# A change to a kernel

A Trainium2 kernel in raw Bass. Each change is traced through the code before it is run; then its result is given, and at the end why.

## The kernel

This version passes the check below. Lines that stand in the diff are not repeated here, as marked.

~~~python
from contextlib import ExitStack
import concourse.bass as bass
from concourse import mybir
F32 = mybir.dt.float32
BF16 = mybir.dt.bfloat16
U32 = mybir.dt.uint32
ALU = mybir.AluOpType
ACT = mybir.ActivationFunctionType
AX_X = mybir.AxisListType.X
PATCH = 16
TOPK = 2
# ... lines 12 to 31 stand in the diff
        def sem(name):
            return ctx.enter_context(nc.semaphore(name))
        def bc(ap, shape):
            return ap.to_broadcast(shape)
        xk = sb("xk", [P, HALVES, CH, HT])
        tokwb_sb = sb("tokwb_sb", [P, CH * D + 1])
# ... lines 38 to 76 stand in the diff
        e_sb = sb("e_sb", [TT, HALVES, NT, TT])
        ssum = sb("ssum", [TT, HALVES, NT])
        srec = sb("srec", [TT, HALVES, NT])
        vs = sb("vs", [TT, HALVES, NT, D])
        sq = sb("sq", [TT, HALVES, 3, NT, D])
        var = sb("var", [TT, HALVES, 3, NT])
        lnv = sb("lnv", [TT, HALVES, 3, NT])
        rstd = sb("rstd", [TT, HALVES, 3, NT])
# ... lines 85 to 91 stand in the diff
        gw = sb("gw", [TT, HALVES, NT, TOPK])
        gden = sb("gden", [TT, HALVES, NT])
# ... lines 94 to 100 stand in the diff
        fin = sb("fin", [TT, HALVES, NT, D])
# ... lines 102 to 133 stand in the diff
        sq_ready = [sem(f"sq_ready{k}") for k in range(3)]
        var_ready = [sem(f"var_ready{k}") for k in range(3)]
# ... lines 136 to 149 stand in the diff
        @block.sync
        def _(sp):
            sp.dma_start(tokwb_sb[:, :], tokw).then_inc(tokw_in, 16)
# ... lines 153 to 168 stand in the diff
                act.wait_ge(h_psum, h + 1)
                nc.scalar.activation(hT[:, h, :], p_h[h], ACT.Identity, bias=tok_b).then_inc(h_ready, 1)
            def exps(h):
                act.wait_ge(smax_ready, h + 1)
                for t in range(NT):
                    nc.scalar.activation(e_sb[:, h, t, :], p_s[h][:, t, :], ACT.Exp, bias=nsmax[:, h, t:t + 1],
                                         accum_out=ssum[:, h, t:t + 1]).then_inc(e_ready, 1)
            def squares(h, k, src):
                nc.scalar.activation(sq[:, h, k, :, :], src, ACT.Square, scale=D ** -0.5).then_inc(sq_ready[k], 1)
            def inverse_deviation(h, k):
                act.wait_ge(var_ready[k], h + 1)
                nc.scalar.activation(lnv[:, h, k, :], var[:, h, k, :], ACT.Ln, bias=eps_t[:, :]).then_inc(ln_ready[k], 1)
                act.wait_ge(ln_ready[k], h + 1)
# ... lines 182 to 213 stand in the diff
            nc.scalar.activation(a2[:, :, :], bc(p_a.unsqueeze(1), [P, 2, D]), ACT.Copy, scale=SCALE).then_inc(a_ready, 1)
            act.wait_ge(tokw_in, 16)
# ... lines 216 to 247 stand in the diff
                dve.wait_ge(t_psum, h + 1)
                nc.vector.tensor_copy(tT[:, h, :], p_t[h]).then_inc(t_ready, 1)
            def softmax_max(h):
                dve.wait_ge(s_psum, h + 1)
                nc.vector.tensor_reduce(nsmax[:, h, :], p_s[h], AX_X, ALU.max, negate=True).then_inc(smax_ready, 1)
            def values(h):
                dve.wait_ge(e_ready, NT * (h + 1))
                nc.vector.reciprocal(srec[:, h, :], ssum[:, h, :]).then_inc(srec_ready, 1)
                dve.wait_ge(srec_ready, h + 1)
                dve.wait_ge(v_psum, h + 1)
                nc.vector.tensor_tensor(vs[:, h, :, :], p_v[h], bc(srec[:, h, :].unsqueeze(2), [TT, NT, D]),
                                        ALU.mult).then_inc(vs_ready, 1)
            def variance(h, k):
                dve.wait_ge(sq_ready[k], h + 1)
                nc.vector.tensor_reduce(var[:, h, k, :], sq[:, h, k, :, :], AX_X, ALU.add).then_inc(var_ready[k], 1)
            def norm1_out(h):
                dve.wait_ge(rstd_ready[0], h + 1)
                shape = [TT, NT, 2, D]
                nc.vector.tensor_tensor(y1d[:, h, :, :, :], bc(p_y[h].unsqueeze(2), shape),
                                        bc(rstd[:, h, 0, :].unsqueeze(2).unsqueeze(3), shape),
# ... lines 268 to 288 stand in the diff
                nc.vector.tensor_tensor(hot[:, h, :, :, :], bc(iota_e[:, :].unsqueeze(1).unsqueeze(1), shape),
                                        bc(topi[:, h, :, 0:TOPK].unsqueeze(3), shape),
                                        ALU.is_equal).then_inc(hot_ready, 1)
                dve.wait_ge(gden_ready, h + 1)
                nc.vector.reciprocal(gw[:, h, :, 0], gden[:, h, :]).then_inc(gw0_ready, 1)
                dve.wait_ge(gw0_ready, h + 1)
                nc.vector.tensor_tensor(gw[:, h, :, 1], gw[:, h, :, 1], gw[:, h, :, 0], ALU.mult).then_inc(gw_ready, 1)
                dve.wait_ge(gw_ready, h + 1)
                dve.wait_ge(hot_ready, h + 1)
                nc.vector.tensor_tensor(hot[:, h, :, :, :], hot[:, h, :, :, :],
                                        bc(gw[:, h, :, :].unsqueeze(3), shape), ALU.mult).then_inc(hotw_ready, 1)
# ... lines 300 to 315 stand in the diff
            def norm3_out(h):
# ... lines 317 to 398 stand in the diff
            variance(1, 2)
            norm3_out(1)
        @block.tensor
        def _(pe):
            def embed(h, j):
                pe.wait_ge(x_in[h][j], 16)
                for c in range(*X_PARTS[j]):
                    half = slice(D * (c % 2), D * (c % 2 + 1))
                    mm = nc.tensor.matmul(p_h[h][half, :], tokw_sb[:, c, :], xk[:, h, c, :],
                                          start=(c < 2), stop=(c >= CH - 2))
                if j == len(X_PARTS) - 1:
                    mm.then_inc(h_psum, 1)
            def mask_scores(h):
                nc.tensor.matmul(p_s[h], ident[:, :], bc(mask[:, :].unsqueeze(1), [TT, NT, TT]),
                                 start=True, stop=False, skip_group_check=True)
            def project(h):
                pe.wait_ge(h_ready, h + 1)
                nc.tensor.matmul(p_t[h], a2[:, :, :].rearrange("p a d -> p (a d)"), hT[:, h, :],
                                 start=True, stop=True).then_inc(t_psum, 1)
            def scores(h):
                pe.wait_ge(t_ready, h + 1)
                for t in range(NT):
                    cols = slice(TT * t, TT * (t + 1))
                    mm = nc.tensor.matmul(p_s[h][:, t, :], hT[:, h, cols], tT[:, h, cols],
                                          start=False, stop=True, skip_group_check=True)
                mm.then_inc(s_psum, 1)
            def value_rows(h):
                for t in range(NT):
                    mm = nc.tensor.matmul(p_v[h][:, t, :], hT[:, h, TT * t:TT * (t + 1)], wv2[:, :],
                                          start=True, stop=True)
# ... lines 429 to 435 stand in the diff
                for t in range(NT):
                    mm = nc.tensor.matmul(p_y[h][:, t, :], e_sb[:, h, t, :], vs[:, h, t, :],
                                          start=False, stop=True, skip_group_check=True)
                mm.then_inc(y_psum, 1)
            def y1_transpose(h):
                pe.wait_ge(y1_ready, h + 1)
                for t in range(NT):
# ... lines 443 to 568 stand in the diff
    import concourse.bacc as bacc
    from concourse.bass_utils import run_bass_kernel_spmd
    a = {k: np.asarray(v) for k, v in inputs.items()}
    x = a["x"]
    B, C, H, W = x.shape
    nh, nw = H // PATCH, W // PATCH
    D, K = a["L0_tok_W"].shape
    E, _, F = a["L0_ffn_w1"].shape
# ... lines 577 to 593 stand in the diff
    args = [nc.dram_tensor(k, v.shape, mybir.dt.from_np(v.dtype), kind="ExternalInput").ap()
            for k, v in arrays.items()]
    out = nc.dram_tensor("out", (B, nh * nw, D), F32, kind="ExternalOutput").ap()
    vit_tower(nc, *args, out)
    r = run_bass_kernel_spmd(nc, [arrays], core_ids=[0])
    return r.results[0]["out"]
~~~

## The check

Each version is built for the chip and then run in the instruction-level simulator with its race detector on. The run must end, and the outputs must be finite and agree with the reference within bounds. A version can fail by a data race, a semaphore race, a deadlock, NaN or inf, wrong values, a read of memory that it has not written, or a refusal by the build. The simulator fills memory that was never written with NaN and refuses most reads of bytes that still belong to an earlier tile.

## Change 1, to the kernel above

~~~diff
--- before.py
+++ after.py
@@ -12,20 +12,22 @@
 EPS = 1e-5
 MASKED = -1.0e10
 OTHER_IMAGE = -1.0e30
-FAR = 4096.0
 TABLES = "natural_log_exp_and_others"
 WARM = 8
-def vit_tower(nc: bass.Bass, x_kt, tokw, small, w1, w2b1, out):
+def vit_tower(nc: bass.Bass, x_kt, tokw, small, w1x, w2, out):
     P, HALVES, CH, HT = x_kt.shape
     D = small.shape[0]
-    PAIRS, F = w1.shape[1], w1.shape[2]
-    E = 2 * PAIRS
+    F, E = w2.shape[0], w2.shape[1] // D
+    PAIRS = E // 2
     N = out.shape[1]
     TT = 2 * N
     NT = HT // TT
     SCALE = float(D) ** -0.5
-    RING = 2
+    RING, GB = 2, 2
+    WG = 2
+    PG = PAIRS // WG
     assert P == 2 * D == F and NT * TT == HT and out.shape[0] * N == HALVES * HT and CH % 2 == 0
+    assert w1x.shape[0] == D + 1 and PG * F == 512
     with ExitStack() as ctx:
         def sb(name, shape, dt=F32):
             return ctx.enter_context(nc.sbuf_tensor(name, shape, dt))
@@ -38,39 +40,27 @@
         tokw_sb = tokwb_sb[:, 0:CH * D].rearrange("p (c d) -> p c d", c=CH)
         tok_b = tokwb_sb[:, CH * D:CH * D + 1]
         small_sb = sb("small_sb", [D, small.shape[1]])
-        w1_sb = sb("w1_sb", [P, PAIRS, F])
-        w2b1_sb = sb("w2b1_sb", [F, E * D + E])
-        w2_sb = w2b1_sb[:, 0:E * D].rearrange("f (e d) -> f e d", e=E)
-        b1_sb = w2b1_sb[:, E * D:E * D + E]
-        wq, wk, wv = (small_sb[:, D * k:D * (k + 1)] for k in range(3))
-        o = 3 * D
-        b2 = small_sb[0:E, o:o + D]
-        o += D
-        gate_w = small_sb[:, o:o + E]
-        o += E
-        gamma, beta = (small_sb[:, o + k:o + k + 1] for k in range(2))
-        gate_b = small_sb[0:E, o + 2:o + 3]
-        steps = sb("steps", [1, P])
-        minus = sb("minus", [1, P])
-        minus2 = sb("minus2", [1, P])
-        ones = sb("ones", [1, P])
-        first = sb("first", [1, TT])
-        second = sb("second", [1, TT])
-        first_far = sb("first_far", [1, TT])
-        second_far = sb("second_far", [1, TT])
+        w1x_sb = sb("w1x_sb", [D + 1, E * F + E])
+        w1x_v = w1x_sb[:, 0:E * F].rearrange("k (r p f) -> k r p f", r=2, p=PAIRS)
+        gatex = w1x_sb[:, E * F:E * F + E]
+        w2_sb = sb("w2_sb", [F, E, D])
+        wq, wk, wv, b2 = (small_sb[:, D * k:D * (k + 1)] for k in range(4))
+        gamma, beta = (small_sb[:, 4 * D + k:4 * D + k + 1] for k in range(2))
         ident = sb("ident", [TT, TT])
-        cen2 = sb("cen2", [P, D])
+        cc2 = sb("cc2", [P, 2, D])
+        cen2, cgc2 = cc2[:, 0, :], cc2[:, 1, :]
+        cenb = sb("cenb", [D + 1, D])
         mask = sb("mask", [TT, TT])
-        other = sb("other", [TT, TT])
         iota_e = sb("iota_e", [TT, E])
         eps_t = sb("eps_t", [TT, 1])
+        one_t = sb("one_t", [P, 1])
         zeros = sb("zeros", [P, 512], BF16)
         gcen = sb("gcen", [D, D])
         a2 = sb("a2", [P, 2, D])
         wv2 = sb("wv2", [P, D])
-        cgc2 = sb("cgc2", [P, D])
-        rows = sb("rows", [TT, D + E])
-        betac, gbias = rows[:, 0:D], rows[:, D:D + E]
+        betac = sb("betac", [TT, D])
+        gate_c = sb("gate_c", [D, E])
+        w1c = sb("w1c", [P, PAIRS, F])
         hT = sb("hT", [P, HALVES, HT])
         tT = sb("tT", [P, HALVES, HT])
         nsmax = sb("nsmax", [TT, HALVES, NT])
@@ -85,7 +75,6 @@
         y1d = sb("y1d", [TT, HALVES, NT, 2, D])
         yb = sb("yb", [TT, HALVES, NT, D])
         y1T = sb("y1T", [P, HALVES, HT])
-        lg = sb("lg", [TT, HALVES, NT, E])
         top = sb("top", [TT, HALVES, NT, 8])
         topi = sb("topi", [TT, HALVES, NT, 8], U32)
         gd = sb("gd", [TT, HALVES, NT])
@@ -94,7 +83,7 @@
         hot = sb("hot", [TT, HALVES, NT, TOPK, E])
         g = sb("g", [TT, HALVES, NT, E])
         gT = sb("gT", [E, HALVES, HT])
-        gb = sb("gb", [P, HALVES, E, HT])
+        xg = sb("xg", [P, HALVES, PAIRS, HT])
         hid = sb("hid", [F, HALVES, E, HT])
         moe = sb("moe", [P, HALVES, HT])
         y3 = sb("y3", [TT, HALVES, NT, D])
@@ -102,32 +91,29 @@
         banks = ctx.enter_context(nc.psum_tensor("banks", [P, 8, 512], F32))
         def tiles(bank, width):
             return banks[0:TT, bank, 0:NT * width].rearrange("p (t d) -> p t d", t=NT)
+        p_a, p_wv, p_cgc, p_betac = banks[:, 5, 0:D], banks[:, 6, 0:D], banks[:, 7, 0:D], banks[0:TT, 7, D:2 * D]
         p_h = [banks[:, b, 0:HT] for b in (0, 4)]
         p_t = [banks[:, b, 0:HT] for b in (1, 5)]
         p_s = [tiles(b, TT) for b in (2, 6)]
         p_v = [tiles(b, D) for b in (3, 7)]
-        p_y = [tiles(b, D) for b in (0, 4)]
-        p_yT = [banks[:, b, 0:HT] for b in (1, 5)]
-        p_lg = [tiles(b, E) for b in (2, 6)]
-        p_gT = [banks[0:E, b, 0:HT] for b in (5, 7)]
+        p_gate = banks[0:D, 1, 0:E]
+        p_w1 = [banks[:, b, :] for b in (2, 3)]
+        p_y = [tiles(b, D) for b in (0, 7)]
+        p_yT = [banks[:, b, 0:HT] for b in (1, 7)]
+        p_lg = [tiles(b, E) for b in (2, 7)]
+        p_gT = [banks[0:E, b, 0:HT] for b in (4, 7)]
+        p_gb = [banks[:, b, 0:HT] for b in (5, 6)]
         p_hid = banks[:, 0:4, 0:HT]
-        p_moe = [banks[:, b, 0:HT] for b in (5, 6)]
-        p_c = [tiles(b, D) for b in (4, 5)]
-        p_cg = [tiles(b, D) for b in (7, 4)]
-        p_a, p_wv, p_cgc = banks[:, 5, 0:D], banks[:, 6, 0:D], banks[:, 7, 0:D]
-        p_rows = banks[0:TT, 7, D:2 * D + E]
-        p_apart, p_iota = banks[0:TT, 6, D:D + TT], banks[0:TT, 6, D + TT:D + TT + E]
-        p_apart2 = banks[:, 6, D + TT + E:2 * D + TT + E]
+        p_moe = [banks[:, b, 0:HT] for b in (4, 7)]
+        p_cc = [tiles(b, 2 * D) for b in (4, 5)]
         X_PARTS = tuple((c, c + 2) for c in range(0, CH, 2))
         x_in = [[sem(f"x_in{h}{c}") for c in range(len(X_PARTS))] for h in range(HALVES)]
         tokw_in, small_in, w1_in, w2_in = (sem(n) for n in ("tokw_in", "small_in", "w1_in", "w2_in"))
-        zeros_ready, eps_ready = sem("zeros_ready"), sem("eps_ready")
-        steps_ready, rows_ready, apart_psum, other_ready = (
-            sem(n) for n in ("steps_ready", "rows_ready", "apart_psum", "other_ready"))
-        cen_ready, ident_ready, iota_ready, below_ready, mask_ready, gcen_ready = (
-            sem(n) for n in ("cen_ready", "ident_ready", "iota_ready", "below_ready", "mask_ready", "gcen_ready"))
-        a_psum, wv_psum, late_psum = sem("a_psum"), sem("wv_psum"), sem("late_psum")
-        a_ready, wv_ready, late_ready = sem("a_ready"), sem("wv_ready"), sem("late_ready")
+        zeros_ready, filled, consts, cenb_ready = (sem(n) for n in ("zeros_ready", "filled", "consts", "cenb_ready"))
+        gcen_ready, a_psum, wv_psum, cgc_psum = (sem(n) for n in ("gcen_ready", "a_psum", "wv_psum", "cgc_psum"))
+        a_ready, wv_ready, cgc_ready = sem("a_ready"), sem("wv_ready"), sem("cgc_ready")
+        gate_psum, gate_ready, w1_psum, w1_ready = (
+            sem(n) for n in ("gate_psum", "gate_ready", "w1_psum", "w1_ready"))
         h_psum, h_ready, t_psum, t_ready = sem("h_psum"), sem("h_ready"), sem("t_psum"), sem("t_ready")
         s_psum, smax_ready, e_ready, srec_ready = sem("s_psum"), sem("smax_ready"), sem("e_ready"), sem("srec_ready")
         v_psum, vs_ready, y_psum = sem("v_psum"), sem("vs_ready"), sem("y_psum")
@@ -136,14 +122,13 @@
         ln_ready = [sem(f"ln_ready{k}") for k in range(3)]
         rstd_ready = [sem(f"rstd_ready{k}") for k in range(3)]
         y1_ready, yb_ready, yT_psum, yT_ready = sem("y1_ready"), sem("yb_ready"), sem("yT_psum"), sem("yT_ready")
-        lg_psum, lg_ready, top_ready, topi_ready = sem("lg_psum"), sem("lg_ready"), sem("top_ready"), sem("topi_ready")
+        lg_psum, top_ready, topi_ready = sem("lg_psum"), sem("top_ready"), sem("topi_ready")
         gd_ready, ge_ready, gden_ready, gw0_ready, gw_ready = (
             sem(n) for n in ("gd_ready", "ge_ready", "gden_ready", "gw0_ready", "gw_ready"))
         hot_ready, hotw_ready, g_ready, gT_psum, gT_ready = (
             sem(n) for n in ("hot_ready", "hotw_ready", "g_ready", "gT_psum", "gT_ready"))
-        gb_in = [[sem(f"gb_in{h}_{e}") for e in range(E)] for h in range(HALVES)]
-        hid_psum, hid_relu, hid_ready = sem("hid_psum"), sem("hid_relu"), sem("hid_ready")
-        moe_psum, moe_ready, c_psum, cg_psum = sem("moe_psum"), sem("moe_ready"), sem("c_psum"), sem("cg_psum")
+        gb_psum, xg_ready, hid_psum, hid_ready = sem("gb_psum"), sem("xg_ready"), sem("hid_psum"), sem("hid_ready")
+        moe_psum, moe_ready, cc_psum = sem("moe_psum"), sem("moe_ready"), sem("cc_psum")
         y3_ready, fin_ready, out_done = sem("y3_ready"), sem("fin_ready"), sem("out_done")
         out_v = out.rearrange("b n d -> (b n) d").rearrange("(h t p) d -> h p t d", h=HALVES, t=NT)
         block = ctx.enter_context(nc.Block())
@@ -153,16 +138,40 @@
             for h in range(HALVES):
                 for j, (c0, c1) in enumerate(X_PARTS):
                     sp.dma_start(xk[:, h, c0:c1, :], x_kt[:, h, c0:c1, :]).then_inc(x_in[h][j], 16)
-            sp.dma_start(w1_sb[:, :, :], w1).then_inc(w1_in, 16)
-            sp.dma_start(w2b1_sb[:, :], w2b1).then_inc(w2_in, 16)
-            for h in range(HALVES):
-                sp.wait_ge(gT_ready, h + 1)
-                for e in range(E):
-                    sp.dma_start(gb[:, h, e, :], bc(gT[e:e + 1, h, :].unsqueeze(1), [1, P, HT])).then_inc(gb_in[h][e], 16)
+            sp.dma_start(w1x_sb[:, :], w1x).then_inc(w1_in, 16)
+            sp.dma_start(w2_sb[:, :, :].rearrange("f e d -> f (e d)"), w2).then_inc(w2_in, 16)
             for h in range(HALVES):
                 sp.wait_ge(fin_ready, h + 1)
                 sp.dma_start(out_v[h], fin[:, h, :, :]).then_inc(out_done, 16)
             sp.wait_ge(out_done, 16 * HALVES)
+        @block.gpsimd
+        def _(pool):
+            nc.gpsimd.memset(cen2, -1.0 / D).then_inc(filled, 1)
+            nc.gpsimd.memset(ident[:, :], 0.0).then_inc(filled, 1)
+            nc.gpsimd.memset(mask[:, :], 0.0).then_inc(filled, 1)
+            nc.gpsimd.memset(cenb[:, :], -1.0 / D).then_inc(filled, 1)
+            nc.gpsimd.memset(eps_t[:, :], EPS).then_inc(consts, 1)
+            nc.gpsimd.memset(one_t[:, :], 1.0).then_inc(consts, 1)
+            nc.gpsimd.iota(iota_e[:, :], pattern=[[1, E]], base=0, channel_multiplier=0,
+                           allow_small_or_imprecise_dtypes=True).then_inc(consts, 1)
+            pool.wait_ge(filled, 4)
+            nc.gpsimd.affine_select(out=cen2, in_=cen2, compare_op=ALU.not_equal, fill=1.0 - 1.0 / D,
+                                    base=0, pattern=[[-1, D]], channel_multiplier=1).then_inc(filled, 1)
+            nc.gpsimd.affine_select(out=mask[:, :], in_=mask[:, :], compare_op=ALU.is_gt, fill=MASKED * SCALE,
+                                    base=0, pattern=[[-1, TT]], channel_multiplier=1).then_inc(filled, 1)
+            nc.gpsimd.affine_select(out=ident[:, :], in_=ident[:, :], compare_op=ALU.not_equal, fill=1.0,
+                                    base=0, pattern=[[-1, TT]], channel_multiplier=1).then_inc(consts, 1)
+            pool.wait_ge(filled, 6)
+            nc.gpsimd.affine_select(out=cen2, in_=cen2, compare_op=ALU.not_equal, fill=1.0 - 1.0 / D,
+                                    base=-D, pattern=[[-1, D]], channel_multiplier=1).then_inc(consts, 1)
+            nc.gpsimd.affine_select(out=mask[:, 0:N], in_=mask[:, 0:N], compare_op=ALU.is_ge, fill=OTHER_IMAGE,
+                                    base=N - 1, pattern=[[0, N]], channel_multiplier=-1).then_inc(consts, 1)
+            nc.gpsimd.affine_select(out=mask[:, N:TT], in_=mask[:, N:TT], compare_op=ALU.is_ge, fill=OTHER_IMAGE,
+                                    base=-N, pattern=[[0, N]], channel_multiplier=1).then_inc(consts, 1)
+            nc.gpsimd.affine_select(out=cenb[:, :], in_=cenb[:, :], compare_op=ALU.not_equal, fill=1.0 - 1.0 / D,
+                                    base=0, pattern=[[-1, D]], channel_multiplier=1).then_inc(cenb_ready, 1)
+            pool.wait_ge(cenb_ready, 1)
+            nc.gpsimd.memset(cenb[D:D + 1, :], 1.0 / D).then_inc(cenb_ready, 1)
         @block.scalar
         def _(act):
             def tokens(h):
@@ -182,32 +191,33 @@
                 nc.scalar.activation(rstd[:, h, k, :], lnv[:, h, k, :], ACT.Exp, scale=-0.5).then_inc(rstd_ready[k], 1)
             def yT_copy(h):
                 act.wait_ge(yT_psum, h + 1)
-                nc.scalar.copy(y1T[:, h, :], p_yT[h]).then_inc(yT_ready, 1)
+                nc.scalar.activation(y1T[:, h, :], p_yT[h], ACT.Identity, bias=one_t[:, :]).then_inc(yT_ready, 1)
+            def w1_copy(k):
+                act.wait_ge(w1_psum, k + 1)
+                nc.scalar.copy(w1c[:, PG * k:PG * (k + 1), :].rearrange("p a f -> p (a f)"), p_w1[k]).then_inc(w1_ready, 1)
             def gate_exp(h):
                 act.wait_ge(gd_ready, h + 1)
                 nc.scalar.activation(gw[:, h, :, 1], gd[:, h, :], ACT.Exp).then_inc(ge_ready, 1)
             def gT_copy(h):
                 act.wait_ge(gT_psum, h + 1)
                 nc.scalar.copy(gT[:, h, :], p_gT[h]).then_inc(gT_ready, 1)
-            def relu(h, e):
-                act.wait_ge(hid_psum, h * PAIRS + e // 2 + 1)
-                nc.scalar.activation(hid[:, h, e, :], p_hid[:, e % 4, :], ACT.Relu,
-                                     bias=b1_sb[:, e:e + 1]).then_inc(hid_relu, 1)
+            def relu(h, p):
+                act.wait_ge(hid_psum, h * PAIRS + p + 1)
+                slot = 2 * (p % RING)
+                nc.scalar.activation(hid[:, h, 2 * p:2 * p + 2, :], p_hid[:, slot:slot + 2, :],
+                                     ACT.Relu).then_inc(hid_ready, 1)
             def moe_copy(h):
                 act.wait_ge(moe_psum, h + 1)
                 nc.scalar.copy(moe[D:P, h, :], p_moe[h][D:P, :]).then_inc(moe_ready, 1)
-            def norm1(h):
+            def squares1(h):
                 act.wait_ge(y_psum, h + 1)
                 squares(h, 0, p_y[h])
-                inverse_deviation(h, 0)
-            def norm2(h):
-                act.wait_ge(c_psum, h + 1)
-                squares(h, 1, p_c[h])
-                inverse_deviation(h, 1)
-            def norm3(h):
+            def squares2(h):
+                act.wait_ge(cc_psum, h + 1)
+                squares(h, 1, p_cc[h][:, :, 0:D])
+            def squares3(h):
                 act.wait_ge(y3_ready, h + 1)
                 squares(h, 2, y3[:, h, :, :])
-                inverse_deviation(h, 2)
             act.dma_start(small_sb[:, :], small).then_inc(small_in, 16)
             nc.scalar.preload_act_table_set(TABLES)
             act.wait_ge(a_psum, 1)
@@ -216,32 +226,46 @@
             tokens(0)
             exps(0)
             tokens(1)
-            act.wait_ge(eps_ready, 1)
-            norm1(0)
+            act.wait_ge(consts, 7)
+            squares1(0)
+            inverse_deviation(0, 0)
+            w1_copy(0)
             yT_copy(0)
             exps(1)
             gate_exp(0)
-            act.wait_ge(w2_in, 16)
+            w1_copy(1)
+            gT_copy(0)
             relu(0, 0)
             relu(0, 1)
+            squares1(1)
             relu(0, 2)
-            gT_copy(0)
-            norm1(1)
             relu(0, 3)
+            inverse_deviation(1, 0)
+            relu(0, 4)
             yT_copy(1)
-            for e in range(4, E):
-                relu(0, e)
-                if e == 8:
-                    gate_exp(1)
+            relu(0, 5)
+            gate_exp(1)
+            relu(0, 6)
+            relu(0, 7)
             gT_copy(1)
-            for e in range(E):
-                relu(1, e)
+            relu(1, 0)
             moe_copy(0)
-            norm2(0)
-            norm3(0)
+            relu(1, 1)
+            relu(1, 2)
+            relu(1, 3)
+            squares2(0)
+            relu(1, 4)
+            inverse_deviation(0, 1)
+            relu(1, 5)
+            relu(1, 6)
+            squares3(0)
+            relu(1, 7)
+            inverse_deviation(0, 2)
             moe_copy(1)
-            norm2(1)
-            norm3(1)
+            squares2(1)
+            inverse_deviation(1, 1)
+            squares3(1)
+            inverse_deviation(1, 2)
         @block.vector
         def _(dve):
             def t_copy(h):
@@ -268,21 +292,17 @@
                                         ALU.mult).then_inc(y1_ready, 1)
             def y1_beta(h):
                 dve.wait_ge(y1_ready, h + 1)
-                nc.vector.tensor_tensor(yb[:, h, :, :], y1d[:, h, :, 0, :], bc(betac.unsqueeze(1), [TT, NT, D]),
+                nc.vector.tensor_tensor(yb[:, h, :, :], y1d[:, h, :, 0, :], bc(betac[:, :].unsqueeze(1), [TT, NT, D]),
                                         ALU.add).then_inc(yb_ready, 1)
-            def gates_top(h):
+            def gates(h):
+                shape = [TT, NT, TOPK, E]
                 dve.wait_ge(lg_psum, h + 1)
-                nc.vector.tensor_tensor(lg[:, h, :, :], p_lg[h], bc(gbias.unsqueeze(1), [TT, NT, E]),
-                                        ALU.add).then_inc(lg_ready, 1)
-                dve.wait_ge(lg_ready, h + 1)
-                for t in range(NT):
-                    nc.vector.max(top[:, h, t, :], lg[:, h, t, :]).then_inc(top_ready, 1)
+                for t in range(NT):
+                    nc.vector.max(top[:, h, t, :], p_lg[h][:, t, :]).then_inc(top_ready, 1)
                 dve.wait_ge(top_ready, NT * (h + 1))
                 nc.vector.tensor_tensor(gd[:, h, :], top[:, h, :, 1], top[:, h, :, 0], ALU.subtract).then_inc(gd_ready, 1)
                 for t in range(NT):
-                    nc.vector.max_index(topi[:, h, t, :], top[:, h, t, :], lg[:, h, t, :]).then_inc(topi_ready, 1)
-            def gates_out(h):
-                shape = [TT, NT, TOPK, E]
+                    nc.vector.max_index(topi[:, h, t, :], top[:, h, t, :], p_lg[h][:, t, :]).then_inc(topi_ready, 1)
                 dve.wait_ge(ge_ready, h + 1)
                 nc.vector.tensor_scalar(gden[:, h, :], gw[:, h, :, 1], 1.0, None, ALU.add).then_inc(gden_ready, 1)
                 dve.wait_ge(topi_ready, NT * (h + 1))
@@ -300,16 +320,17 @@
                 dve.wait_ge(hotw_ready, h + 1)
                 nc.vector.tensor_tensor(g[:, h, :, :], hot[:, h, :, 0, :], hot[:, h, :, 1, :],
                                         ALU.add).then_inc(g_ready, 1)
-            def gate_hidden(h, e):
-                dve.wait_ge(hid_relu, h * E + e + 1)
-                dve.wait_ge(gb_in[h][e], 16)
-                nc.vector.tensor_tensor(hid[:, h, e, :], hid[:, h, e, :], gb[:, h, e, :], ALU.mult).then_inc(hid_ready, 1)
+            def gate_tokens(h, p):
+                dve.wait_ge(gb_psum, h * PAIRS + p + 1)
+                nc.vector.tensor_tensor(xg[:, h, p, :], p_gb[p % GB], y1T[:, h, :], ALU.mult).then_inc(xg_ready, 1)
+            def moe_add(h):
+                dve.wait_ge(moe_psum, h + 1)
+                nc.vector.tensor_tensor(moe[0:D, h, :], p_moe[h][0:D, :], y1T[0:D, h, :], ALU.add).then_inc(moe_ready, 1)
             def norm2_out(h):
                 dve.wait_ge(rstd_ready[1], h + 1)
-                dve.wait_ge(cg_psum, h + 1)
                 dve.wait_ge(yb_ready, h + 1)
                 for t in range(NT):
-                    ins = nc.vector.scalar_tensor_tensor(out=y3[:, h, t, :], in0=p_cg[h][:, t, :],
+                    ins = nc.vector.scalar_tensor_tensor(out=y3[:, h, t, :], in0=p_cc[h][:, t, D:2 * D],
                                                          scalar=rstd[:, h, 1, t:t + 1], in1=yb[:, h, t, :],
                                                          op0=ALU.mult, op1=ALU.add)
                 ins.then_inc(y3_ready, 1)
@@ -317,82 +338,51 @@
                 dve.wait_ge(rstd_ready[2], h + 1)
                 nc.vector.tensor_tensor(fin[:, h, :, :], y3[:, h, :, :],
                                         bc(rstd[:, h, 2, :].unsqueeze(2), [TT, NT, D]), ALU.mult).then_inc(fin_ready, 1)
-            def moe_add(h):
-                dve.wait_ge(moe_psum, h + 1)
-                nc.vector.tensor_tensor(moe[0:D, h, :], p_moe[h][0:D, :], y1T[0:D, h, :], ALU.add).then_inc(moe_ready, 1)
             nc.vector.memset(zeros[:, :], 0.0).then_inc(zeros_ready, 1)
-            nc.vector.memset(steps[:, 0:1], 0.0).then_inc(steps_ready, 1)
-            nc.vector.memset(ones[:, :], 1.0).then_inc(rows_ready, 1)
-            nc.vector.memset(first[:, 0:N], 1.0).then_inc(rows_ready, 1)
-            nc.vector.memset(first[:, N:TT], 0.0).then_inc(rows_ready, 1)
-            nc.vector.memset(second[:, 0:N], 0.0).then_inc(rows_ready, 1)
-            nc.vector.memset(second[:, N:TT], 1.0).then_inc(rows_ready, 1)
-            nc.vector.memset(first_far[:, 0:N], FAR).then_inc(rows_ready, 1)
-            nc.vector.memset(first_far[:, N:TT], 0.0).then_inc(rows_ready, 1)
-            nc.vector.memset(second_far[:, 0:N], 0.0).then_inc(rows_ready, 1)
-            nc.vector.memset(second_far[:, N:TT], FAR).then_inc(rows_ready, 1)
-            nc.vector.memset(eps_t[:, :], EPS).then_inc(eps_ready, 1)
-            for k in range(7):
-                n = 1 << k
-                dve.wait_ge(steps_ready, k + 1)
-                nc.vector.tensor_scalar(steps[:, n:2 * n], steps[:, 0:n], float(n), None, ALU.add).then_inc(steps_ready, 1)
-            dve.wait_ge(steps_ready, 8)
-            nc.vector.tensor_scalar(minus[:, :], steps[:, :], -1.0, None, ALU.mult).then_inc(rows_ready, 1)
-            nc.vector.tensor_scalar(minus2[:, :].rearrange("o (a d) -> o a d", a=2),
-                                    bc(steps[:, 0:D].unsqueeze(1), [1, 2, D]), -1.0, None,
-                                    ALU.mult).then_inc(rows_ready, 1)
-            dve.wait_ge(apart_psum, 1)
-            nc.vector.tensor_scalar(cen2[:, :], p_apart2, 0.0, -1.0 / D, ALU.is_equal, ALU.add).then_inc(cen_ready, 1)
-            nc.vector.tensor_scalar(ident[:, :], p_apart, 0.0, None, ALU.is_equal).then_inc(ident_ready, 1)
-            nc.vector.tensor_scalar(other[:, :], p_apart, FAR / 2, OTHER_IMAGE, ALU.is_ge, ALU.mult).then_inc(other_ready, 1)
-            nc.vector.tensor_scalar(mask[:, :], p_apart, 0.0, MASKED * SCALE, ALU.is_ge, ALU.mult).then_inc(below_ready, 1)
-            nc.vector.tensor_copy(iota_e[:, :], p_iota).then_inc(iota_ready, 1)
-            dve.wait_ge(other_ready, 1)
-            dve.wait_ge(below_ready, 1)
-            nc.vector.tensor_tensor(mask[:, :], mask[:, :], other[:, :], ALU.add).then_inc(mask_ready, 1)
             dve.wait_ge(small_in, 16)
-            dve.wait_ge(cen_ready, 1)
+            dve.wait_ge(consts, 7)
             nc.vector.tensor_scalar(gcen[:, :], cen2[0:D, :], gamma, None, ALU.mult).then_inc(gcen_ready, 1)
             dve.wait_ge(wv_psum, 1)
             nc.vector.tensor_copy(wv2[:, :], p_wv).then_inc(wv_ready, 1)
+            dve.wait_ge(cgc_psum, 1)
+            nc.vector.tensor_copy(cgc2, p_cgc).then_inc(cgc_ready, 1)
+            nc.vector.tensor_copy(betac[:, :], p_betac).then_inc(cgc_ready, 1)
             t_copy(0)
             softmax_max(0)
             values(0)
-            dve.wait_ge(late_psum, 1)
-            nc.vector.tensor_copy(cgc2[:, :], p_cgc).then_inc(late_ready, 1)
-            nc.vector.tensor_copy(rows[:, :], p_rows).then_inc(late_ready, 1)
+            variance(0, 0)
             t_copy(1)
-            variance(0, 0)
+            dve.wait_ge(gate_psum, 1)
+            nc.vector.tensor_copy(gate_c[:, :], p_gate).then_inc(gate_ready, 1)
+            norm1_out(0)
             softmax_max(1)
-            norm1_out(0)
-            dve.wait_ge(iota_ready, 1)
-            dve.wait_ge(late_ready, 2)
-            gates_top(0)
-            gates_out(0)
+            gates(0)
+            gate_tokens(0, 0)
+            gate_tokens(0, 1)
             values(1)
+            gate_tokens(0, 2)
+            gate_tokens(0, 3)
             variance(1, 0)
+            gate_tokens(0, 4)
+            gate_tokens(0, 5)
             norm1_out(1)
+            gate_tokens(0, 6)
+            gate_tokens(0, 7)
+            dve.wait_ge(cgc_ready, 2)
             y1_beta(0)
-            for e in range(2):
-                gate_hidden(0, e)
-            gates_top(1)
-            gate_hidden(0, 2)
-            gates_out(1)
-            for e in range(3, E):
-                gate_hidden(0, e)
+            gates(1)
+            for p in range(4):
+                gate_tokens(1, p)
+            moe_add(0)
+            gate_tokens(1, 4)
+            gate_tokens(1, 5)
+            variance(0, 1)
+            gate_tokens(1, 6)
+            gate_tokens(1, 7)
+            norm2_out(0)
             y1_beta(1)
-            for e in range(E):
-                gate_hidden(1, e)
-                if e == 3:
-                    moe_add(0)
-                if e == 5:
-                    variance(0, 1)
-                if e == 7:
-                    norm2_out(0)
-                if e == 9:
-                    variance(0, 2)
-                if e == 11:
-                    norm3_out(0)
+            variance(0, 2)
+            norm3_out(0)
             moe_add(1)
             variance(1, 1)
             norm2_out(1)
@@ -429,7 +419,7 @@
                 mm.then_inc(v_psum, 1)
             def residual(h):
                 for t in range(NT):
-                    nc.tensor.matmul(p_y[h][:, t, :], hT[:, h, TT * t:TT * (t + 1)], cen2[:, :],
+                    nc.tensor.matmul(p_y[h][:, t, :], hT[:, h, TT * t:TT * (t + 1)], cen2,
                                      start=(t == 0), stop=False, skip_group_check=True)
             def attend(h):
                 pe.wait_ge(vs_ready, h + 1)
@@ -443,126 +433,170 @@
                     mm = nc.tensor.transpose(p_yT[h][:, TT * t:TT * (t + 1)],
                                              y1d[:, h, t, :, :].rearrange("p a d -> p (a d)"), ident[:, :])
                 mm.then_inc(yT_psum, 1)
+            def w1_centre(k):
+                for r in range(2):
+                    mm = nc.tensor.matmul(p_w1[k][D * r:D * (r + 1), :], cenb[:, :],
+                                          w1x_v[:, r, PG * k:PG * (k + 1), :].rearrange("k p f -> k (p f)"),
+                                          start=True, stop=True)
+                mm.then_inc(w1_psum, 1)
             def logits(h):
                 pe.wait_ge(yT_ready, h + 1)
                 for t in range(NT):
-                    mm = nc.tensor.matmul(p_lg[h][:, t, :], y1T[0:D, h, TT * t:TT * (t + 1)], gate_w, start=True, stop=True)
+                    mm = nc.tensor.matmul(p_lg[h][:, t, :], y1T[0:D, h, TT * t:TT * (t + 1)], gate_c[:, :],
+                                          start=True, stop=True)
                 mm.then_inc(lg_psum, 1)
             def gates_transpose(h):
                 pe.wait_ge(g_ready, h + 1)
                 for t in range(NT):
                     mm = nc.tensor.transpose(p_gT[h][:, TT * t:TT * (t + 1)], g[:, h, t, :], ident[:, :])
                 mm.then_inc(gT_psum, 1)
+            def gates_spread(h, p):
+                i = h * PAIRS + p
+                pe.wait_ge(g_ready, h + 1)
+                if i >= GB:
+                    pe.wait_ge(xg_ready, i - GB + 1)
+                for t in range(NT):
+                    mm = nc.tensor.transpose(p_gb[p % GB][:, TT * t:TT * (t + 1)],
+                                             bc(g[:, h, t, 2 * p:2 * p + 2].unsqueeze(2), [TT, 2, D]), ident[:, :])
+                mm.then_inc(gb_psum, 1)
             def experts_in(h, p):
                 i = h * PAIRS + p
+                pe.wait_ge(xg_ready, i + 1)
                 if i >= RING:
-                    pe.wait_ge(hid_relu, 2 * (i - RING + 1))
+                    pe.wait_ge(hid_ready, i - RING + 1)
                 for r in range(2):
                     rows = slice(D * r, D * (r + 1))
-                    mm = nc.tensor.matmul(p_hid[:, (2 * p + r) % 4, :], w1_sb[rows, p, :], y1T[rows, h, :],
+                    mm = nc.tensor.matmul(p_hid[:, 2 * (p % RING) + r, :], w1c[rows, p, :], xg[rows, h, p, :],
                                           start=True, stop=True)
                 mm.then_inc(hid_psum, 1)
             def experts_out(h, p):
-                pe.wait_ge(hid_ready, h * E + 2 * p + 2)
+                pe.wait_ge(hid_ready, h * PAIRS + p + 1)
                 for r in range(2):
                     e = 2 * p + r
                     mm = nc.tensor.matmul(p_moe[h][D * r:D * (r + 1), :], w2_sb[:, e, :], hid[:, h, e, :],
-                                          start=(p == 0 and r == 1), stop=(p == PAIRS - 1))
+                                          start=(p == 0), stop=(p == PAIRS - 1))
                 if p == PAIRS - 1:
                     mm.then_inc(moe_psum, 1)
             def experts_bias(h):
                 pe.wait_ge(gT_ready, h + 1)
-                nc.tensor.matmul(p_moe[h][0:D, :], b2, gT[:, h, :], start=True, stop=False)
+                nc.tensor.matmul(p_moe[h][0:D, :], b2[0:E, :], gT[:, h, :], start=False, stop=False)
             def combine(h):
                 pe.wait_ge(moe_ready, 2 * (h + 1))
-                for dst, cen, done in ((p_c[h], cen2, c_psum), (p_cg[h], cgc2, cg_psum)):
-                    for t in range(NT):
-                        mm = nc.tensor.matmul(dst[:, t, :], moe[:, h, TT * t:TT * (t + 1)], cen[:, :],
-                                              start=True, stop=True)
-                    mm.then_inc(done, 1)
+                for t in range(NT):
+                    mm = nc.tensor.matmul(p_cc[h][:, t, :], moe[:, h, TT * t:TT * (t + 1)],
+                                          cc2[:, :, :].rearrange("p a d -> p (a d)"), start=True, stop=True)
+                mm.then_inc(cc_psum, 1)
             def keep_warm(n, bank):
                 for _ in range(n):
                     nc.tensor.matmul(banks[:, bank, :], zeros[:, 0:P], zeros[:, :], start=True, stop=True)
             pe.wait_ge(zeros_ready, 1)
-            keep_warm(8, 4)
+            keep_warm(WARM, 4)
+            pe.wait_ge(consts, 7)
             pe.wait_ge(small_in, 16)
             for r in range(2):
                 mm = nc.tensor.matmul(p_a[D * r:D * (r + 1), :], wq, wk, start=True, stop=True)
             mm.then_inc(a_psum, 1)
-            pe.wait_ge(tokw_in, 16)
-            embed(0, 0)
-            embed(0, 1)
-            pe.wait_ge(steps_ready, 8)
-            pe.wait_ge(rows_ready, 11)
-            for k, (rows, cols) in enumerate(((ones, steps), (minus, ones), (first, second_far), (second, first_far))):
-                nc.tensor.matmul(p_apart, rows[:, 0:TT], cols[:, 0:TT], start=(k == 0), stop=(k == 3))
-            nc.tensor.matmul(p_iota, ones[:, 0:TT], steps[:, 0:E], start=True, stop=True)
-            nc.tensor.matmul(p_apart2, ones[:, :], steps[:, 0:D], start=True, stop=False)
-            nc.tensor.matmul(p_apart2, minus2[:, :], ones[:, 0:D], start=False, stop=True).then_inc(apart_psum, 1)
-            embed(0, 2)
-            keep_warm(1, 3)
-            pe.wait_ge(cen_ready, 1)
-            pe.wait_ge(mask_ready, 1)
             for r in range(2):
                 mm = nc.tensor.matmul(p_wv[D * r:D * (r + 1), :], wv, cen2[0:D, :], start=True, stop=True)
             mm.then_inc(wv_psum, 1)
+            pe.wait_ge(tokw_in, 16)
+            embed(0, 0)
+            pe.wait_ge(gcen_ready, 1)
+            for r in range(2):
+                nc.tensor.matmul(p_cgc[D * r:D * (r + 1), :], cen2[0:D, :], gcen[:, :], start=True, stop=True)
+            nc.tensor.matmul(p_betac, bc(beta, [D, TT]), cen2[0:D, :], start=True, stop=True).then_inc(cgc_psum, 1)
+            embed(0, 1)
+            embed(0, 2)
+            mask_scores(0)
             pe.wait_ge(a_ready, 1)
             project(0)
-            mask_scores(0)
             pe.wait_ge(wv_ready, 1)
             value_rows(0)
             scores(0)
             residual(0)
             embed(1, 0)
-            pe.wait_ge(gcen_ready, 1)
-            for r in range(2):
-                nc.tensor.matmul(p_cgc[D * r:D * (r + 1), :], cen2[0:D, :], gcen[:, :], start=True, stop=True)
-            nc.tensor.matmul(p_rows[:, 0:D], bc(beta, [D, TT]), cen2[0:D, :], start=True, stop=True)
-            nc.tensor.matmul(p_rows[:, D:D + E], bc(gate_b, [E, TT]), ident[0:E, 0:E], start=True,
-                             stop=True).then_inc(late_psum, 1)
             embed(1, 1)
             embed(1, 2)
             mask_scores(1)
             attend(0)
             project(1)
-            pe.wait_ge(late_ready, 2)
+            pe.wait_ge(w1_in, 16)
+            pe.wait_ge(cenb_ready, 2)
+            nc.tensor.matmul(p_gate, cenb[:, :], gatex, start=True, stop=True).then_inc(gate_psum, 1)
+            pe.wait_ge(cgc_ready, 2)
             value_rows(1)
             scores(1)
+            w1_centre(0)
+            pe.wait_ge(gate_ready, 1)
+            y1_transpose(0)
+            keep_warm(2, 0)
+            pe.wait_ge(w1_ready, 1)
+            logits(0)
+            w1_centre(1)
+            keep_warm(8, 0)
+            gates_spread(0, 0)
+            pe.wait_ge(e_ready, 2 * NT)
+            gates_spread(0, 1)
+            gates_transpose(0)
+            pe.wait_ge(w1_ready, 2)
+            experts_in(0, 0)
+            experts_in(0, 1)
+            pe.wait_ge(vs_ready, 2)
             residual(1)
-            keep_warm(2, 1)
-            y1_transpose(0)
-            keep_warm(2, 5)
-            logits(0)
-            pe.wait_ge(w1_in, 16)
-            experts_in(0, 0)
-            pe.wait_ge(lg_ready, 1)
-            experts_in(0, 1)
-            keep_warm(6, 5)
-            gates_transpose(0)
+            attend(1)
+            gates_spread(0, 2)
+            gates_spread(0, 3)
+            pe.wait_ge(w2_in, 16)
+            pe.wait_ge(gT_ready, 1)
+            experts_out(0, 0)
             experts_in(0, 2)
-            attend(1)
             experts_in(0, 3)
-            pe.wait_ge(gT_ready, 1)
-            keep_warm(2, 5)
+            gates_spread(0, 4)
+            gates_spread(0, 5)
+            experts_out(0, 1)
+            experts_out(0, 2)
+            experts_in(0, 4)
+            experts_in(0, 5)
             y1_transpose(1)
-            experts_in(0, 4)
+            gates_spread(0, 6)
+            gates_spread(0, 7)
+            experts_bias(0)
+            experts_out(0, 3)
+            experts_out(0, 4)
             logits(1)
-            for p in range(5, PAIRS):
-                experts_in(0, p)
-            pe.wait_ge(w2_in, 16)
-            experts_bias(0)
-            experts_out(0, 0)
+            experts_in(0, 6)
+            experts_in(0, 7)
+            experts_out(0, 5)
+            experts_out(0, 6)
+            gates_spread(1, 0)
+            gates_spread(1, 1)
             gates_transpose(1)
-            for p in range(PAIRS):
-                experts_in(1, p)
-                if p + 1 < PAIRS:
-                    experts_out(0, p + 1)
+            experts_out(0, 7)
+            experts_in(1, 0)
+            experts_in(1, 1)
+            gates_spread(1, 2)
+            gates_spread(1, 3)
+            pe.wait_ge(gT_ready, 2)
+            experts_out(1, 0)
+            experts_in(1, 2)
+            experts_in(1, 3)
+            gates_spread(1, 4)
+            gates_spread(1, 5)
+            combine(0)
+            experts_out(1, 1)
+            experts_out(1, 2)
+            experts_in(1, 4)
+            experts_in(1, 5)
+            gates_spread(1, 6)
+            gates_spread(1, 7)
             experts_bias(1)
-            experts_out(1, 0)
-            combine(0)
-            for p in range(1, PAIRS):
-                experts_out(1, p)
-            pe.wait_ge(sq_ready[1], 1)
+            experts_out(1, 3)
+            experts_out(1, 4)
+            experts_in(1, 6)
+            experts_in(1, 7)
+            experts_out(1, 5)
+            experts_out(1, 6)
+            experts_out(1, 7)
             combine(1)
 def kernel(**inputs):
     import numpy as np
@@ -577,17 +611,19 @@
     tokens = B * nh * nw
     ch = K // 128
     xt = x.reshape(B, C, nh, PATCH, nw, PATCH).transpose(1, 3, 5, 0, 2, 4).reshape(ch, 128, 2, tokens // 2)
-    gate_b = np.pad(a["L0_ffn_gate_b"], (0, D - E))
     b2 = np.pad(a["L0_ffn_b2"], ((0, D - E), (0, 0)))
+    w1 = a["L0_ffn_w1"].reshape(E // 2, 2, D, F).transpose(2, 1, 0, 3).reshape(D, E * F)
+    b1 = a["L0_ffn_b1"].reshape(E // 2, 2, F).transpose(1, 0, 2).reshape(1, E * F)
     tokw = a["L0_tok_W"].T.reshape(ch, 128, D).transpose(1, 0, 2).reshape(128, ch * D)
     tok_b = np.pad(a["L0_tok_b"], (0, 128 - D))
     arrays = {
         "x_kt": xt.transpose(1, 2, 0, 3),
         "tokw": np.concatenate([tokw, tok_b[:, None]], axis=1),
-        "small": np.concatenate([a["L0_attn_Wq"], a["L0_attn_Wk"], a["L0_attn_Wv"], b2, a["L0_ffn_gate_w"],
-                                 a["L0_ffn_gamma"][:, None], a["L0_ffn_beta"][:, None], gate_b[:, None]], axis=1),
-        "w1": a["L0_ffn_w1"].reshape(E // 2, 2, D, F).transpose(1, 2, 0, 3).reshape(2 * D, E // 2, F),
-        "w2b1": np.concatenate([a["L0_ffn_w2"].transpose(1, 0, 2).reshape(F, E * D), a["L0_ffn_b1"].T], axis=1),
+        "small": np.concatenate([a["L0_attn_Wq"], a["L0_attn_Wk"], a["L0_attn_Wv"], b2,
+                                 a["L0_ffn_gamma"][:, None], a["L0_ffn_beta"][:, None]], axis=1),
+        "w1x": np.concatenate([np.concatenate([w1, b1], axis=0),
+                               np.concatenate([a["L0_ffn_gate_w"], a["L0_ffn_gate_b"][None]], axis=0)], axis=1),
+        "w2": a["L0_ffn_w2"].transpose(1, 0, 2).reshape(F, E * D),
     }
     arrays = {k: np.ascontiguousarray(v) for k, v in arrays.items()}
     nc = bacc.Bacc("TRN2", target_bir_lowering=False, num_devices=1)
~~~

### Trace

1. Hunks in order.
- Signature and sizes: `w1x` and `w2` replace `w1` and `w2b1`. GB=2, WG=2, PG=PAIRS/2.
- SBUF: adds `w1x_sb`, `cc2`, `cenb`, `one_t`, `gate_c`, `w1c`, `xg`. Drops `gb`, `lg`, `rows` and the step rows.
- PSUM: half 1 keeps `p_y`, `p_yT`, `p_lg`, `p_gT` and `p_moe` in bank 7. `p_gb` uses 5 and 6, `p_w1` 2 and 3, `p_gate` 1, `p_cc` 4 and 5.
- Semaphores: `filled`, `consts`, `cenb_ready`, `cgc_*`, `gate_*`, `w1_*`, `gb_psum`, `xg_ready`, `cc_psum`.
- Queues: Pool builds the constants. ACT, DVE and PE orders are rewritten.
- Host arrays are repacked.

2. Pool. Four memsets raise `filled` to 4. Three more instructions give `consts` 3. `pool.wait_ge(filled, 4)` precedes the first selects; cen2 and mask raise `filled` to 6, ident makes `consts` 4. After `wait_ge(filled, 6)` come the second cen2 select and the two mask halves, for `consts` 7. Every consumer waits for 7, the full total, so no subset can meet it. The Trainium skill's GPSIMD page warns that consecutive Pool instructions do not order the cores, but each in-place reread has its wait, and row 64 of `cenb` is rewritten only after `wait_ge(cenb_ready, 1)`.

3. Mask values. Within one image the old mask was MASKED where j-i>=0; the new one keeps 0 where p-j>0 and fills the rest, which is the same set. The column halves set OTHER_IMAGE for p>=N in columns below N, and for p<N in the others. Replacing instead of adding differs only below fp32 rounding. cen2 has 1-1/D at p=j and p=D+j, as wanted.

4. Does the new algebra hold? cenb is I-1/D over 64 rows plus a row of 1/D. So w1c = w1 - colmean + b1/D. `y1T` is now y1+1 through `bias=one_t[:, :]`, and y1 sums to zero over D because it comes from centred matrices. (y1+1)·w1c = y1·w1 + b1. The gate logits follow likewise. Gates are softmax weights or 0, hence nonnegative, so relu(g·z)=g·relu(z). The extra 1 in `moe_add` is killed by cen2 and by cgc = cen·diag(gamma)·cen. The values are right.

5. Host layout. w1 becomes (D, r, p, f) and b1 becomes (r, p, f), matching `w1x_v`. `w2` is (F, E·D), matching `w2_sb`. `small` has 4D+2 columns, and gamma sits at 4D. `b2[0:E, :]` takes the unpadded rows. The argument order matches the dictionary.

6. PE prologue banks. p_a (5), p_wv (6) and p_cgc/p_betac (7) use disjoint quadrants or columns; `start=True` clears bits only, not data. project(1) into 5 follows `a_ready`. mask_scores(1) into 6 follows `wv_ready`. value_rows(1) into 7 follows `cgc_ready, 2`. p_gate into 1 follows t_ready 1, waited in scores(0).

7. w1_centre(0) writes bank 2, where p_s[0] was read by ACT. attend(0) waited `vs_ready`, behind `e_ready`, behind `smax_ready`; closed. w1_centre(1) writes bank 3; p_v[0] was read before that same vs_ready. logits(0) into bank 2 waits `w1_ready, 1`. y1_transpose(0) into bank 1 waits `gate_ready`. keep_warm(…, 0) writes p_y[0]'s bank after y1_ready 1, which follows the squares and norm1_out.

8. First expert trips. gates_spread(0,0) enters bank 5 after t_ready 2. gates_spread(0,1) enters bank 6 after `e_ready, 2 * NT`. gates_transpose(0) enters 4 after h_ready 2. experts_in(0,0) takes banks 0 and 1 with xg_ready 1, p_yT[0] having been read (yT_ready 1). experts_in(0,1) takes banks 2 and 3; p_lg[0] was fully read before g_ready, since `topi_ready` is waited within gates, and `w1_ready, 2` covers p_w1[1]. The two row tiles of a pair write different banks.

9. Rings. experts_in(0,2) waits xg 3 and hid 1; relu(0,0) has read banks 0 and 1. gates_spread(0,2) waits xg 1. At the middle, i=8: spread waits xg 7, experts_in waits xg 9 and hid 7. At the end, i=15: spread waits xg 14, experts_in waits xg 16 and hid 14. Each is the correct reuse distance. One relu now increments `hid_ready` once per pair, and experts_out waits h·8+p+1.

10. Bank 7 chain: values(1) reads, then `vs_ready, 2`, residual and attend. Squares and norm1_out read, then y1_ready 2, transpose. yT_ready 2 precedes logits(1). g_ready 2 precedes gates_transpose(1). `gT_ready, 2` precedes experts_out(1,0). Closed at every link.

11. Bank 4: gT_ready 1 precedes experts_out(0,0), whose two halves each start their own quadrants. experts_bias accumulates with start=False into rows 0 to 63, whose bits are set. combine(0) waits moe_ready 2. Could moe_copy(1) supply one of those two? It needs moe_psum 2, raised after combine(0) in PE order; no. combine(1) writes bank 5 after xg 16, so p_gb[0] is free. Both halves' `moe` reads use different quadrants per engine.

12. Deadlock, early. DVE t_copy(1) follows variance(0,0), which needs ACT squares1(0), needing attend(0), issued before project(1). ACT w1_copy(0) precedes yT_copy(0), and PE issues w1_centre(0) before y1_transpose(0). gates(0) waits ge_ready 1; ACT reaches gate_exp(0) after exps(1), fed by softmax_max(1), which precedes gates(0). w1_copy(1) then gT_copy(0) need only PE work already queued.

13. Deadlock, middle. ACT squares1(1) waits y_psum 2; attend(1) needs vs_ready 2 from values(1), after xg 2 only. inverse_deviation(1,0) needs variance(1,0), after gate_tokens(0,3), fed by gates_spread(0,3). y1_transpose(1) needs norm1_out(1), after xg 6, which spread(0,5) feeds. gate_exp(1) on ACT sits before relu(0,6); gates(1) needs logits(1), issued before experts_in(0,6). No cycle.

14. Deadlock, late. combine(0) needs moe_add(0), after gate_tokens(1,3), and moe_copy(0), after relu(1,0). squares2(0) follows relu(1,3), queued before combine(0). variance(0,1) precedes gate_tokens(1,6), and ACT squares2(0) needs no xg 15. squares3(0) precedes relu(1,7) on ACT and needs norm2_out(0), which follows gate_tokens(1,7); spread(1,7) waits only xg 14. experts_in(1,7) waits hid 14, relu(1,5), which lies earlier on ACT. It runs out.

15. Operands. `max` and `max_index` read p_lg from PSUM with one PSUM tensor and E=16 values; the Trainium skill's PSUM page exempts the match/find pair from the one-PSUM-input limit anyway. gate_tokens has one PSUM input. y1T reaches DVE through gb_psum, as PE waited yT_ready in logits(h). relu spans two banks on read. `p_w1` outputs are exactly 512 columns. Contraction over 65 partitions is under 128.

16. Is `bc(g[...2p:2p+2].unsqueeze(2), [TT, 2, D])` legal as a transpose input? It has 128 columns with steps 1 and 0, and partitions stay in dim 0. Output is 128 by TT. mask_scores already gives a matmul a 3-D broadcast moving operand, and beta a step-0 stationary one; the builder's check on a 3-D transpose input is not visible. p_cc needs NT·128 <= 512, and NT is not printed.

17. Weighing. No wait, bank or value fault was found. The riskiest access is PE reusing p_gb while DVE reads it, closed by `pe.wait_ge(xg_ready, i - GB + 1)`. What remains is the builder's view of the broadcast transpose and the unseen NT. The forecast is a pass.

Verdict before the run: it passes the check (chance of passing: 84 in 100).

### Result

The version was refused by the build.

~~~text
AssertionError: matmul: the stationary operand (lhsT) lowers to [[128, 72], [1, 2], [0, 64]], which must be a [K, M] pattern with exactly one free dimension (got 3 dims including the partition dim); slice or rearrange lhsT so its free dims merge (the compiler back end: "RHS AP can only have one free dimension")
  line 633, in kernel: vit_tower(nc, *args, out)
  line 391, in vit_tower: @block.tensor
  line 537, in _: gates_spread(0, 0)
  line 459, in gates_spread: mm = nc.tensor.transpose(p_gb[p % GB][:, TT * t:TT * (t + 1)],
~~~

## Trying a fix

Step 16 left this operand's legality open; the build refuses it. In `gates_spread(0, 0)` the first input of `nc.tensor.transpose` is the stationary operand. `bc(g[:, h, t, 2 * p:2 * p + 2].unsqueeze(2), [TT, 2, D])` lowers to 72 partitions of row step 128, then `[1, 2]` for the two gates and `[0, 64]` for the copies. Steps 1 and 0 cannot merge, so two free dimensions remain where one is allowed. A repair can fill both 64-row halves of `p_gb` through stationary operands with one free dimension. One identity matmul per gate does so, in the step-0 form that `bc(beta, [D, TT])` already uses, without an extra buffer. No other printed stationary operand has two unmergeable free dimensions; `mask_scores` broadcasts its moving operand.

~~~diff
--- before.py
+++ after.py
@@ -457,6 +457,9 @@
                     pe.wait_ge(xg_ready, i - GB + 1)
                 for t in range(NT):
-                    mm = nc.tensor.transpose(p_gb[p % GB][:, TT * t:TT * (t + 1)],
-                                             bc(g[:, h, t, 2 * p:2 * p + 2].unsqueeze(2), [TT, 2, D]), ident[:, :])
+                    for r in range(2):
+                        e = 2 * p + r
+                        mm = nc.tensor.matmul(p_gb[p % GB][D * r:D * (r + 1), TT * t:TT * (t + 1)],
+                                              bc(g[:, h, t, e:e + 1], [TT, D]), ident[:, :],
+                                              start=True, stop=True)
                 mm.then_inc(gb_psum, 1)
             def experts_in(h, p):
~~~

Each stationary operand is now 72 partitions by one step-0 run of 64, and each output holds one gate across its 64 rows. Every `start=True` clears only bits, so columns from earlier `t` keep their data. `mm` still names the last matmul, so `gb_psum` rises once per pair and every count stands. The build stopped at the first `gates_spread`, so a later tensor instruction or the simulated run may still show a hidden fault; none is visible in the printed waits. Chance of passing: 83 in 100.

The patched version passed the check.

The passing run confirms that one-step stationary operands build and that the race detector finds nothing and the outputs agree; the patched version was not run on a chip. The patch cures the fault: `p_gb` receives the same rows under the same waits. It gives up the single instruction per pair and `t`, now two plain matmuls in place of a transpose.

## Why change 1 failed

The Trainium skill's TensorE page gives a transpose as in.T @ identity and a matmul as lhsT.T @ rhs, so the data is stationary. Two free dims with counts above 1 merge only if the outer step equals the inner step times the inner count; a step-0 inner dim makes that product 0, and the outer step here is 1. The limit of one free dimension is the build's, read from its message. Before the change `gates_transpose` passed plain rows of `g`, and the copies over partitions came from DMAs into `gb`.

On a chip. The build refuses this version, so no program exists and nothing reaches a chip.

The trace in hindsight. Step 16 stopped on the right operand but left its legality open. It cited `mask_scores`, whose 3-D broadcast is the moving operand, and `beta`, which is stationary but has one free dim. Neither answers for a stationary operand with two unmergeable dims, and step 17 still forecast a pass, which was wrong. The printed code hinted at the limit: `project` and `y1_transpose` both flatten their stationary operand with `rearrange("p a d -> p (a d)")`.

Step 16 also left NT open. The message settles it: the row of `g` is 128 = 2 · NT · 16, so NT is 4 and `p_cc` needs exactly 512 columns, which fit. The patched version passed, so the check shows no second fault behind the refusal.

To carry over. When a change feeds a view with several free dims, broadcast or not, to a matmul or transpose, decide which operand is stationary (for `transpose`, the input), write out its step and count pairs, and confirm that the free dims merge into one. A multi-dim broadcast accepted as a moving operand is no evidence for the stationary side.
